# Pipelined graph network with GRU update and two-expert feed-forward over 16 graphs

A Trainium2 kernel in raw Bass, and a series of changes to it. Each change is traced through the code, then its result is given.

The kernel runs 16 graphs through a software pipeline: iteration g does the graph part of graph g, the tail of graph g-1 and the expert feed-forward of graph g-2, switched by `gnn`, `tail`, `ffn` and `more`. Iterations 0, 1, 2, 15, 16 and 17 are written out and the rest sit in a `Fori` loop. PE does the convolutions, distances, gates and expert products in PSUM banks such as `G0`, `G1`, `G2`, `M`, `C2` and `Y`. ACT applies activations and makes many of the float32r high parts, DVE makes other high parts, DVE and Pool make the low parts and the elementwise work, and SP moves data. Each engine runs its own instruction stream, and counting semaphores with per-graph thresholds order the streams against each other.

## The inputs

The reference program's inputs, by name, type and shape:

~~~text
x: float32 [16, 512, 128]
adj: float32 [16, 512, 512]
L0_gnn_w_se: float32 [3, 128]
L0_gnn_b_se: float32 [3]
L0_gnn_conv1_w: float32 [128, 128, 1]
L0_gnn_bn1_g: float32 [128]
L0_gnn_bn1_b: float32 [128]
L0_gnn_bn1_m: float32 [128]
L0_gnn_bn1_v: float32 [128]
L0_gnn_conv2_w: float32 [128, 128, 17]
L0_gnn_bn2_g: float32 [128]
L0_gnn_bn2_b: float32 [128]
L0_gnn_bn2_m: float32 [128]
L0_gnn_bn2_v: float32 [128]
L0_gnn_w_msg: float32 [128, 128]
L0_gnn_b_msg: float32 [128]
L0_gnn_w_ih: float32 [384, 256]
L0_gnn_b_ih: float32 [384]
L0_gnn_w_hh: float32 [384, 128]
L0_gnn_b_hh: float32 [384]
L0_ffn_gamma: float32 [128]
L0_ffn_beta: float32 [128]
L0_ffn_Wr: float32 [128, 8]
L0_ffn_br: float32 [8]
L0_ffn_W1: float32 [8, 128, 256]
L0_ffn_b1: float32 [8, 256]
L0_ffn_W2: float32 [8, 256, 128]
L0_ffn_b2: float32 [8, 128]
~~~

## The kernel

This version passes the check below. Parts that the changes do not touch are left out, as marked.

~~~python
from contextlib import ExitStack
import numpy as np
import concourse.bass as bass
from concourse import mybir
F32 = mybir.dt.float32
F32R = mybir.dt.float32r
U32 = mybir.dt.uint32
ALU = mybir.AluOpType
ACT = mybir.ActivationFunctionType
P = 128
GRAPHS = 16
NODES = 512
NT = NODES // P
TAPS = 17
PAD = TAPS // 2
SPACE = 3
S_ROWS = [0, SPACE, 2 * SPACE, 3 * SPACE, 64, 64 + SPACE, 96, 96 + SPACE]
EXPERTS = 8
HALVES = 2
EPS = 1e-5
LAG = 2
PARTS = 3
SLOTS = 4
RINGS = 3
SE, CONV1, MSG = 0, 1, 2
CONV_A = 3
TAPS_A = (TAPS + 1) // 2
CONV_B = CONV_A + TAPS_A
TAPS_B = TAPS // 2
IH = CONV_B + TAPS_B
HH = IH + 6
W1 = HH + 3
W2 = W1 + 16
BLOCKS = W2 + 16
CONV_S = BLOCKS
WCOLS = BLOCKS * P
HALF = NODES // 2
PADDED = NODES + 2 * PAD
(V_G1, V_G2, V_V1, V_V2, V_B1, V_B2, V_M1, V_M2, V_IH, V_HH, V_GAMMA, V_BETA, V_SE, V_EB1, V_BR, V_BM,
 V_WR) = (0, 1, 2, 3, 4, 5, 6, 7, 8, 11, 14, 15, 16, 17, 33, 33 + EXPERTS, 34 + EXPERTS)
VCOLS = V_WR + EXPERTS
D_SC1, D_SC2, D_BI1, D_BI2, D_R, D_Z = range(6)
C_ID = 0
C_GU = C_ID + P
C_GV = C_GU + 1
C_DU = C_GV + 1
C_DV = C_DU + 1
C_IOTA = C_DV + 1
C_HALF = C_IOTA + EXPERTS
CCOLS = C_HALF + NT
# ... lines 51 to 64 left out
def gnn_moe(nc, x, adj_t, weights, b2_rows, vectors, consts, w_rows, out):
# ... lines 66 to 68 left out
    with ExitStack() as ctx:
        def sb(name, shape, dt=F32):
            return ctx.enter_context(nc.sbuf_tensor(name, shape, dt))
        def under(name, shape, dt=F32):
            with nc.sbuf_tensor(name, shape, dt) as tensor:
                return tensor
        def bank(name):
            return ctx.enter_context(nc.psum_tensor(name, [P, 512], F32))
        def sem(name):
            return ctx.enter_context(nc.semaphore(name))
# ... lines 79 to 155 left out
        HB = (H0, H1)
        DIST = (G1, G2, G1, G2)
# ... lines 158 to 193 left out
        def hi(block, width=P):
            return w_hi[:, block * P:block * P + width]
        def lo(block, width=P):
            return w_lo[:, block * P:block * P + width]
        def is_graph(g, n):
            return isinstance(g, int) and g == n
        def wait_split(engine, f, n):
            if not is_graph(f, GRAPHS - 1):
                engine.wait_ge(hw_lo, 16 * f + n + 1)
            elif n % 2:
                engine.wait_ge(hw_lo_dve, n // 2 + 1)
            else:
                engine.wait_ge(hw_lo, 16 * f + n // 2 + 1)
        def hidden_bank(e, h, gnn):
            return (G1, C2)[h] if not gnn and e >= 2 and e % 2 == 0 else HB[h]
        def run(engine, iteration):
            iteration(0, True, False, False, True)
            iteration(1, True, True, False, True)
            iteration(2, True, True, True, True)
            with engine.Fori(3, GRAPHS - 1) as g:
                iteration(g, True, True, True, True)
            iteration(GRAPHS - 1, True, True, True, False)
            iteration(GRAPHS, False, True, True, False)
            iteration(GRAPHS + 1, False, False, True, False)
        block = ctx.enter_context(nc.Block())
        @block.sync
        def _(sp):
            def load(name):
                first, blocks, raw = parts[name]
                sp.dma_start(raw, weights[:, first * P:(first + blocks) * P]).then_inc(w_loaded[name], 16)
            sp.dma_start(x_ln[:], x_v[0]).then_inc(x_ln_loaded, 16)
            sp.dma_start(vec[:], vectors).then_inc(vec_loaded, 16)
            sp.dma_start(cst[:], consts).then_inc(cst_loaded, 16)
            for name in ("first", "conv_a", "conv_b"):
                load(name)
            sp.dma_start(b2_raw, b2_rows).then_inc(b2_loaded, 16)
            sp.dma_start(adj[:], adj_v[0]).then_inc(adj_loaded, 16)
            load("gates")
            load("w1")
            sp.wait_ge(w_lo_done["conv_a"], 1)
            sp.wait_ge(w_lo_done["conv_b"], 1)
            load("w2")
            def broadcast(f, e):
                sp.wait_ge(hw_f32, 16 * f + 2 * (e - 2) + 2)
                sp.dma_start(wb[:, e % 2, :], w_rows[e:e + 1, :].broadcast_to([P, NODES])).then_inc(wb_loaded[e % 2], 16)
            def iteration(g, gnn, tail, ffn, more):
                d, f = g - 1, g - 2
                if more:
                    sp.wait_ge(xl_ready, g + 1)
                    sp.dma_start(x_ln[:], x_v[g + 1]).then_inc(x_ln_loaded, 16)
                if ffn:
                    broadcast(f, 2)
                    broadcast(f, 3)
                if gnn:
                    if tail:
                        sp.wait_ge(x1_ready, d + 1)
                    sp.dma_start(x_res[:], x_v[g]).then_inc(x_res_loaded, 16)
                if ffn:
                    broadcast(f, 4)
                    broadcast(f, 5)
                if more:
                    sp.wait_ge(a_prod, NT * g + NT)
                    sp.dma_start(adj[:], adj_v[g + 1]).then_inc(adj_loaded, 16)
                if ffn:
                    broadcast(f, 6)
                    broadcast(f, 7)
                if tail:
                    sp.wait_ge(wT_f32, d + 1)
                    sp.dma_start(w_rows, wT).then_inc(w_stored, 16)
                    sp.wait_ge(w_stored, 16 * d + 16)
                    for e in range(2):
                        sp.dma_start(wb[:, e, :], w_rows[e:e + 1, :].broadcast_to([P, NODES])).then_inc(wb_loaded[e], 16)
                if ffn:
                    sp.wait_ge(final_done, f + 1)
                    sp.dma_start(out_v[f], o_s[:]).then_inc(out_stored, 16)
            run(sp, iteration)
            sp.wait_ge(out_stored, 16 * GRAPHS)
        @block.tensor
        def _(pe):
            ident = cst[:, C_ID:C_ID + P]
            def product(psum, w, rhs_h, rhs_l, start=True, stop=True):
                pe.matmul(psum, hi(w), rhs_h, start=start, stop=False)
                pe.matmul(psum, hi(w), rhs_l, start=False, stop=False)
                return pe.matmul(psum, lo(w), rhs_h, start=False, stop=stop)
            def transposes(psum, tile):
                for t in range(NT):
                    last = pe.transpose(psum[:, t * P:(t + 1) * P], tile[:, t * P:(t + 1) * P], ident)
                return last
            def flat(tile):
                return tile[:, :, :].rearrange("p t d -> p (t d)")
            def conv_sum(a, b):
                for i in range(a, b):
                    w = CONV_S + i if i < TAPS_B else CONV_A + i
                    last = product(C2[:, 0:HALF], w, cv_h[:, 2, i:i + HALF], cv_l[:, 2, i:i + HALF],
                                   start=(i == 0), stop=(i == TAPS_A - 1))
                if b == TAPS_A:
                    last.then_inc(pe_conv_s, 1)
            def conv_diff(a, b):
                for k in range(a, b):
                    h, i = divmod(k, TAPS_A)
                    last = product(C2[:, h * HALF:(h + 1) * HALF], CONV_A + k, cv_h[:, h, i:i + HALF],
                                   cv_l[:, h, i:i + HALF], start=(i == 0), stop=(k in (TAPS_A - 1, TAPS - 1)))
                if b == TAPS:
                    last.then_inc(pe_conv2, 1)
            def dist(j):
                pe.matmul(DIST[j][:], u_s[:, j * P:(j + 1) * P], v_s[:], start=True, stop=True).then_inc(pe_dist, 1)
            def hidden(f, e, gnn):
                before = 1 if gnn or e < 2 else 2
                for h in range(HALVES):
                    if e >= before and (gnn or e != 2):
                        pe.wait_ge(gelu_done, 16 * f + 2 * (e - before) + h + 1)
                    product(hidden_bank(e, h, gnn)[:], W1 + 2 * e + h, xnT_h[:], xnT_l[:]).then_inc(pe_h, 1)
            def normalized(d):
                pe.wait_ge(xn_ready, d + 1)
                transposes(G0, flat(xn)).then_inc(pe_xnT, 1)
            def second(f, e):
                if e == 0:
                    pe.wait_ge(wT_split, f + 1)
                    if not is_graph(f, 0):
                        pe.wait_ge(final_done, f)
                    pe.matmul(Y[:], b2_s[:], wT_s[:], start=True, stop=False)
                for h in range(HALVES):
                    wait_split(pe, f, 2 * e + h)
                    slot = (e % RINGS) * HALVES + h
                    last = product(Y[:], W2 + 2 * e + h, hw_h[:, slot, :], hw_l[:, slot, :], start=False,
                                   stop=(e == EXPERTS - 1 and h == 1))
                last.then_inc(pe_y, 1)
            def iteration(g, gnn, tail, ffn, more):
# ... lines 322 to 337 left out
                if tail:
                    pe.wait_ge(gru_step, 3 * d + 3)
                    transposes(G2, gr).then_inc(pe_outT, 1)
                if gnn:
                    conv_sum(5, TAPS_A)
                if ffn:
                    hidden(f, 2, gnn)
                    second(f, 0)
                if is_graph(g, 2):
                    pe.wait_ge(stacked, 1)
                if gnn:
                    pe.wait_ge(msg_f32, g + 1)
                    pe.wait_ge(h1_f32, g + 1)
                    for t in range(NT):
                        last = pe.transpose(M[:, t * P:(t + 1) * P], msg_f[:, t * P:(t + 1) * P], ident)
                    last.then_inc(pe_msgT, 1)
                if ffn:
                    hidden(f, 3, gnn)
                if gnn:
                    if is_graph(g, 0):
                        pe.wait_ge(w_lo_done["conv_b"], 1)
                    pe.wait_ge(both_f32, g + 1)
                    pe.wait_ge(diff_split, g + 1)
                    conv_diff(0, 4)
                if ffn:
                    second(f, 1)
                if gnn:
                    if is_graph(g, 0):
                        pe.wait_ge(rows_set, 1)
                    pe.wait_ge(uv_split, g + 1)
                    dist(0)
                    if tail:
                        pe.wait_ge(x1_ready, d + 1)
                    dist(1)
                    conv_diff(4, 7)
                if tail and gnn and ffn:
                    normalized(d)
                if gnn:
                    conv_diff(7, 10)
                if ffn:
                    hidden(f, 4, gnn)
                    second(f, 2)
                if tail and not gnn:
                    normalized(d)
                if gnn:
                    pe.wait_ge(exp_done, NT * g + 1)
                    dist(2)
                    pe.wait_ge(exp_done, NT * g + 2)
                    dist(3)
                if gnn:
                    conv_diff(10, TAPS)
                if ffn:
                    second(f, 3)
                    hidden(f, 5, gnn)
                if tail and not ffn:
                    normalized(d)
                if gnn:
                    if is_graph(g, 0):
                        pe.wait_ge(w_lo_done["gates"], 1)
                    pe.wait_ge(exp_done, NT * g + 3)
                    product(G1[:], HH + 1, xlT_h[:], xlT_l[:], stop=False)
                    pe.wait_ge(exp_done, NT * g + 4)
                    product(G2[:], HH, xlT_h[:], xlT_l[:], stop=False)
                if tail:
                    pe.wait_ge(xnT_f32, d + 1)
                if gnn:
                    for j in range(NT):
                        pe.wait_ge(a_split, NT * g + j + 1)
                        pe.matmul(G0[:], msg_h[:, j, :], a_h[:, j, :], start=(j == 0), stop=False)
                        pe.matmul(G0[:], msg_h[:, j, :], a_l[:, j, :], start=False, stop=False)
                        last = pe.matmul(G0[:], msg_l[:, j, :], a_h[:, j, :], start=False, stop=(j == NT - 1))
# ... lines 409 to 429 left out
                if tail:
# ... lines 431 to 433 left out
                    if is_graph(d, 0):
                        pe.wait_ge(zeroed, 2)
                    transposes(G2, flat(w_tok)).then_inc(pe_wT, 1)
                if gnn:
# ... lines 438 to 445 left out
                if gnn:
                    product(C2[:], IH + 2, xc_h[:], xc_l[:], stop=False)
                    product(C2[:], IH + 5, nm_h[:], nm_l[:], start=False).then_inc(pe_n, 1)
                if is_graph(g, 1):
                    pe.wait_ge(w_lo_done["w1"], 1)
                    pe.wait_ge(w_lo_done["w2"], 1)
# ... lines 452 to 455 left out
                    pe.wait_ge(xnT_split, d + 1)
                    hidden(d, 0, gnn)
                if ffn:
                    pe.wait_ge(y_copied, f + 1)
                    for t in range(NT):
                        last = pe.transpose(Y[:, t * P:(t + 1) * P], y_s[:, t * P:(t + 1) * P], ident)
                    last.then_inc(pe_yT, 1)
            pe.wait_ge(cst_loaded, 16)
            pe.wait_ge(vec_loaded, 16)
            pe.wait_ge(xl_ready, 1)
            transposes(M, flat(xl)).then_inc(pe_xT, 1)
            pe.wait_ge(w_lo_done["first"], 1)
            run(pe, iteration)
        @block.scalar
        def _(act):
            def operands_hi(g):
                act.wait_ge(s_f32, g + 1)
                nc.scalar.copy(u_s[0:96, :], s_f[0:96, :])
                nc.scalar.copy(v_s[0:64, :], s_f[0:64, :])
                nc.scalar.copy(v_s[96:P, :], s_f[96:P, :]).then_inc(uv_hi, 1)
            def w_hi_part(name):
                first, blocks, raw = parts[name]
                if name == "conv_s":
                    act.wait_ge(conv_summed, 1)
                else:
                    act.wait_ge(w_loaded[name], 16)
                nc.scalar.copy(w_hi[:, first * P:(first + blocks) * P], raw).then_inc(w_hi_done[name], 1)
            def gelu(f, e, gnn):
                for h in range(HALVES):
                    n = 2 * e + h
                    act.wait_ge(pe_h, 16 * f + n + 1)
                    if n >= SLOTS:
                        act.wait_ge(hw_f32, 16 * f + n - SLOTS + 1)
                    nc.scalar.activation(ge[:, n % SLOTS, :], hidden_bank(e, h, gnn)[:], ACT.Gelu,
                                         bias=vec[:, V_EB1 + n:V_EB1 + n + 1]).then_inc(gelu_done, 1)
            def hidden_hi(f, e):
                for h in range(HALVES):
                    n = 2 * e + h
                    act.wait_ge(hw_f32, 16 * f + n + 1)
                    if e >= RINGS and h == 0:
                        act.wait_ge(pe_y, EXPERTS * f + e - RINGS + 1)
                    nc.scalar.copy(hw_h[:, (e % RINGS) * HALVES + h, :], hw[:, n % SLOTS, :]).then_inc(hw_hi, 1)
            def iteration(g, gnn, tail, ffn, more):
                d, f = g - 1, g - 2
                if ffn:
                    gelu(f, 0, gnn)
                if gnn:
                    act.wait_ge(pe_conv1, g + 1)
                    nc.scalar.activation(h1[:, PAD:PAD + NODES], M[:], ACT.Relu, scale=dv[:, D_SC1:D_SC1 + 1],
                                         bias=dv[:, D_BI1:D_BI1 + 1]).then_inc(h1_f32, 1)
                    act.wait_ge(pe_s, g + 1)
                    nc.scalar.activation(s_f[0:64, :], G1[0:64, :], ACT.Identity, bias=vec[0:64, V_SE:V_SE + 1])
                    nc.scalar.activation(s_f[64:P, :], G1[64:P, :], ACT.Square,
                                         bias=vec[64:P, V_SE:V_SE + 1]).then_inc(s_f32, 1)
                if ffn:
                    gelu(f, 1, gnn)
                    hidden_hi(f, 0)
                if gnn:
                    act.wait_ge(pe_msg, g + 1)
                    nc.scalar.activation(msg_f, G0[:], ACT.Relu, bias=vec[:, V_BM:V_BM + 1]).then_inc(msg_f32, 1)
                    if not ffn:
                        operands_hi(g)
                if ffn:
                    hidden_hi(f, 1)
                if gnn:
                    act.wait_ge(pe_conv_s, g + 1)
                    nc.scalar.activation(both[:], C2[:, 0:HALF], ACT.Identity, scale=dv[:, D_SC2:D_SC2 + 1],
                                         bias=dv[:, D_BI2:D_BI2 + 1]).then_inc(both_f32, 1)
                if ffn:
                    gelu(f, 2, gnn)
                if gnn:
                    if ffn:
                        operands_hi(g)
                    act.wait_ge(pe_msgT, g + 1)
                    nc.scalar.copy(msg_h[:, :, :].rearrange("p t d -> p (t d)"), M[:]).then_inc(msg_hi, 1)
                if ffn:
                    hidden_hi(f, 2)
                    gelu(f, 3, gnn)
                if ffn:
                    hidden_hi(f, 3)
                if gnn:
                    for j in range(NT):
                        act.wait_ge(pe_dist, NT * g + j + 1)
                        nc.scalar.activation(ex[:, j, :], DIST[j][:], ACT.Exp, scale=2.0).then_inc(exp_done, 1)
                if is_graph(g, 0):
                    w_hi_part("w1")
                if is_graph(g, 1):
                    w_hi_part("w2")
                if ffn:
                    gelu(f, 4, gnn)
                if tail:
                    act.wait_ge(pe_xnT, d + 1)
                    nc.scalar.activation(xnT[:], G0[:], ACT.Identity, scale=vec[:, V_GAMMA:V_GAMMA + 1],
                                         bias=vec[:, V_BETA:V_BETA + 1]).then_inc(xnT_f32, 1)
# ... lines 550 to 552 left out
                if gnn:
                    act.wait_ge(xc_pre, g + 1)
                    nc.scalar.activation(xc_h[:], xc[:], ACT.Relu).then_inc(xc_hi, 1)
                if ffn:
                    hidden_hi(f, 5)
                if gnn:
                    act.wait_ge(pe_nmp, g + 1)
                    nc.scalar.copy(nm_h[:], G0[:]).then_inc(nmp_hi, 1)
                if ffn:
                    gelu(f, 6, gnn)
                if tail:
                    act.wait_ge(rt_step, ROUTER_STEPS * d + ROUTER_GAP)
                    nc.scalar.activation(gap_t[:], gap[:], ACT.Tanh, scale=0.5).then_inc(gap_tanh, 1)
                if ffn:
                    hidden_hi(f, 6)
                if gnn:
                    act.wait_ge(pe_r, g + 1)
                    nc.scalar.activation(tr[:], G2[:], ACT.Tanh, scale=0.5,
                                         bias=dv[:, D_R:D_R + 1]).then_inc(r_tanh, 1)
                    act.wait_ge(pe_z, g + 1)
                    nc.scalar.activation(tz[:], G1[:], ACT.Tanh, scale=0.5,
                                         bias=dv[:, D_Z:D_Z + 1]).then_inc(z_tanh, 1)
                if ffn:
                    gelu(f, 7, gnn)
                    hidden_hi(f, 7)
                if tail:
                    act.wait_ge(pe_wT, d + 1)
                    nc.scalar.copy(wT, G2[0:EXPERTS, :]).then_inc(wT_f32, 1)
                    nc.scalar.copy(wT_s[:], G2[:]).then_inc(wT_hi, 1)
                if more:
                    act.wait_ge(pe_xT, g + 2)
                    act.wait_ge(xlT_kept, g + 1)
                    nc.scalar.copy(xlT[:], M[:]).then_inc(xlT_f32, 1)
                if gnn:
                    act.wait_ge(gate_step, 3 * g + 3)
                    nc.scalar.activation(nn[:], tr[:], ACT.Tanh, bias=vec[:, V_IH + 2:V_IH + 3]).then_inc(n_tanh, 1)
                if ffn:
                    act.wait_ge(pe_y, EXPERTS * f + EXPERTS)
                    nc.scalar.copy(y_s, Y[:]).then_inc(y_copied, 1)
            w_hi_part("first")
            act.wait_ge(pe_xT, 1)
            nc.scalar.copy(xlT[:], M[:]).then_inc(xlT_f32, 1)
            for name in ("conv_s", "conv_a"):
                w_hi_part(name)
            act.wait_ge(b2_loaded, 16)
            nc.scalar.copy(b2_s[:], b2_raw).then_inc(b2_hi, 1)
            for name in ("conv_b", "gates"):
                w_hi_part(name)
            act.wait_ge(vec_loaded, 16)
            act.wait_ge(dv_step, 5)
            run(act, iteration)
        @block.gpsimd
        def _(pool):
            def w_lo_part(name):
                first, blocks, raw = parts[name]
                cols = slice(first * P, (first + blocks) * P)
                pool.wait_ge(w_hi_done[name], 1)
                nc.gpsimd.tensor_tensor(w_lo[:, cols], raw, w_hi[:, cols].bitcast(F32),
                                        ALU.subtract).then_inc(w_lo_done[name], 1)
            def iteration(g, gnn, tail, ffn, more):
                d, f = g - 1, g - 2
                def hidden_lo(e):
                    for h in range(1 if is_graph(f, GRAPHS - 1) else HALVES):
                        n = 2 * e + h
                        slot = (e % RINGS) * HALVES + h
                        pool.wait_ge(hw_hi, 16 * f + n + 1)
                        nc.gpsimd.tensor_tensor(hw_l[:, slot, :], hw[:, n % SLOTS, :],
                                                hw_h[:, slot, :].bitcast(F32), ALU.subtract).then_inc(hw_lo, 1)
                if ffn:
                    hidden_lo(0)
# ... lines 623 to 627 left out
                if gnn:
                    if tail:
                        pool.wait_ge(gru_step, 3 * d + 3)
                    pool.wait_ge(both_f32, g + 1)
                    pairs = "p (m h) -> p m h"
                    nc.gpsimd.tensor_tensor(xc[:].rearrange(pairs, h=2), xlT[:].rearrange(pairs, h=2),
                                            both[:].unsqueeze(2).broadcast_to([P, HALF, 2]),
                                            ALU.add).then_inc(xc_base, 1)
                if ffn:
                    hidden_lo(2)
# ... lines 638 to 642 left out
                if gnn:
                    for j in range(NT):
                        pool.wait_ge(a_hi, NT * g + j + 1)
                        nc.gpsimd.tensor_tensor(a_l[:, j, :], ex[:, j, :], a_h[:, j, :].bitcast(F32),
                                                ALU.subtract).then_inc(a_split, 1)
                if ffn:
                    hidden_lo(4)
# ... lines 650 to 656 left out
            nc.gpsimd.memset(h1[:, 0:PAD], 0.0)
            nc.gpsimd.memset(h1[:, PAD + NODES:], 0.0).then_inc(zeroed, 1)
            nc.gpsimd.memset(w_tok[:], 0.0).then_inc(zeroed, 1)
            pool.wait_ge(cst_loaded, 16)
            pool.wait_ge(dv_step, 1)
# ... lines 662 to 666 left out
            nc.gpsimd.tensor_tensor(parts["conv_s"][2], parts["conv_a"][2][:, 0:TAPS_B * P], parts["conv_b"][2],
                                    ALU.add).then_inc(conv_summed, 1)
            w_lo_part("conv_b")
            w_lo_part("gates")
            run(pool, iteration)
        @block.vector
        def _(dve):
            def w_lo_part(name):
                first, blocks, raw = parts[name]
                cols = slice(first * P, (first + blocks) * P)
                dve.wait_ge(w_hi_done[name], 1)
                nc.vector.tensor_tensor(w_lo[:, cols], raw, w_hi[:, cols].bitcast(F32),
                                        ALU.subtract).then_inc(w_lo_done[name], 1)
            def v2(tile):
                return tile[:, :, :].rearrange("p t d -> p (t d)")
            def split(src, dst_h, dst_l, hi_done, lo_done, g):
                nc.vector.tensor_copy(dst_h, src).then_inc(hi_done, 1)
                dve.wait_ge(hi_done, g + 1)
                nc.vector.tensor_tensor(dst_l, src, dst_h.bitcast(F32), ALU.subtract).then_inc(lo_done, 1)
            def stack(tile, src, pattern, a=0, b=P):
                return nc.vector.scalar_tensor_tensor(out=tile[a:b, :], in0=tile[a:b, :].bitcast(F32),
                                                      scalar=cst[a:b, pattern:pattern + 1], in1=src[a:b, :],
                                                      op0=ALU.mult, op1=ALU.add)
            def carry_wait():
                nc.vector.memset(spare[:], 0.0)
            def statistics(src, step, g, scale, bias):
                for t in range(NT):
                    last = nc.vector.bn_stats(st[:, t, :], src[:, t, :])
                last.then_inc(step, 1)
                dve.wait_ge(step, 3 * g + 1)
                carry_wait()
                for t in range(NT):
                    last = nc.vector.bn_aggr(mv[:, t, :], st[:, t, :])
                last.then_inc(step, 1)
                dve.wait_ge(step, 3 * g + 2)
                nc.vector.tensor_scalar(ve[:], mv[:, :, 1], scale, bias, ALU.mult, ALU.add).then_inc(step, 1)
            def normalize(dst, src, rstd_done, ready, g):
                dve.wait_ge(rstd_done, g + 1)
                for t in range(NT):
                    last = nc.vector.tensor_scalar(dst[:, t, :], src[:, t, :], mv[:, t, 0:1], rs[:, t:t + 1],
                                                   ALU.subtract, ALU.mult)
                last.then_inc(ready, 1)
            def router_steps(d):
                done = [0]
                def step(instruction):
                    done[0] += 1
                    instruction.then_inc(rt_step, 1)
                    dve.wait_ge(rt_step, ROUTER_STEPS * d + done[0])
                def choose():
# ... lines 716 to 722 left out
                    step(last)
                    nc.vector.tensor_tensor(gap[:], top[:, :, 0], top[:, :, 1], ALU.subtract).then_inc(rt_step, 1)
                    done[0] += 1
                    assert done[0] == ROUTER_GAP
# ... lines 727 to 730 left out
                def weights_of():
                    iota = cst[:, C_IOTA:C_IOTA + EXPERTS].unsqueeze(1).broadcast_to([P, NT * 2, EXPERTS])
                    hots = hot[:, :, :, :].rearrange("p t k e -> p (t k) e")
                    picks = pick[:, :, :].rearrange("p t k -> p (t k)").unsqueeze(2)
                    nc.vector.tensor_tensor(hots, iota, picks.broadcast_to([P, NT * 2, EXPERTS]), ALU.is_equal)
                    dve.wait_ge(gap_tanh, d + 1)
                    nc.vector.tensor_scalar(w12[:, :, 0], gap_t[:], 0.5, 0.5, ALU.mult, ALU.add)
                    step(nc.vector.tensor_scalar(w12[:, :, 1], gap_t[:], -0.5, 0.5, ALU.mult, ALU.add))
                    w12s = w12[:, :, :].rearrange("p t k -> p (t k)").unsqueeze(2)
                    step(nc.vector.tensor_tensor(hots, hots, w12s.broadcast_to([P, NT * 2, EXPERTS]), ALU.mult))
                    for r in range(4):
                        last = nc.vector.tensor_tensor(w_tok[:, :, 32 * r:32 * r + EXPERTS], hot[:, :, 0, :],
                                                       hot[:, :, 1, :], ALU.add)
                    step(last)
                    assert done[0] == ROUTER_STEPS
                return choose, weights_of
            def operands_lo(g):
                dve.wait_ge(uv_hi, g + 1)
                stack(u_s, s_f, C_DU, 0, 96)
                stack(v_s, s_f, C_DV, 0, 64)
                stack(v_s, s_f, C_DV, 96, P).then_inc(uv_split, 1)
            def gru(g):
                dve.wait_ge(n_tanh, g + 1)
                nc.vector.tensor_tensor(gr[:], xlT_keep[:], nn[:], ALU.subtract).then_inc(gru_step, 1)
                dve.wait_ge(z_tanh, g + 1)
                dve.wait_ge(gru_step, 3 * g + 1)
                nc.vector.scalar_tensor_tensor(out=gr[:], in0=tz[:], scalar=1.0, in1=gr[:], op0=ALU.add,
                                               op1=ALU.mult).then_inc(gru_step, 1)
                dve.wait_ge(gru_step, 3 * g + 2)
                nc.vector.scalar_tensor_tensor(out=gr[:], in0=gr[:], scalar=0.5, in1=nn[:], op0=ALU.mult,
                                               op1=ALU.add).then_inc(gru_step, 1)
            def weigh(f, e):
                for h in range(HALVES):
                    n = 2 * e + h
                    dve.wait_ge(gelu_done, 16 * f + n + 1)
                    if h == 0:
                        dve.wait_ge(wb_loaded[e % 2], 64 * f + 16 * (e // 2) + 16)
                    if n >= SLOTS:
                        wait_split(dve, f, n - SLOTS)
                    nc.vector.tensor_tensor(hw[:, n % SLOTS, :], ge[:, n % SLOTS, :], wb[:, e % 2, :],
                                            ALU.mult).then_inc(hw_f32, 1)
                if is_graph(f, GRAPHS - 1):
                    n = 2 * e + 1
                    slot = (e % RINGS) * HALVES + 1
                    dve.wait_ge(hw_hi, 16 * f + n + 1)
                    nc.vector.tensor_tensor(hw_l[:, slot, :], hw[:, n % SLOTS, :], hw_h[:, slot, :].bitcast(F32),
                                            ALU.subtract).then_inc(hw_lo_dve, 1)
            def iteration(g, gnn, tail, ffn, more):
                d, f = g - 1, g - 2
                def differences():
                    if tail and ffn:
                        dve.wait_ge(w_stored, 16 * f + 16)
                    nc.vector.tensor_tensor(diff[:, 0, :], h1[:, 0:PADDED:2], h1[:, 1:PADDED:2], ALU.subtract)
                    nc.vector.tensor_tensor(diff[:, 1, :], h1[:, 2:PADDED + 2:2], h1[:, 1:PADDED:2],
                                            ALU.subtract).then_inc(diff_f32, 1)
                    dve.wait_ge(diff_f32, g + 1)
                    split(diff[:], cv_h[:, 0:2, :], cv_l[:, 0:2, :], diff_hi, diff_split, g)
                if tail:
                    choose, weights_of = router_steps(d)
                if gnn:
                    dve.wait_ge(h1_f32, g + 1)
                    split(h1[:, 1:PADDED:2], cv_h[:, 2, :], cv_l[:, 2, :], odd_hi, odd_split, g)
                    if is_graph(g, 1):
                        gru(d)
                    if not ffn:
                        differences()
                        operands_lo(g)
                if ffn:
                    weigh(f, 0)
                    weigh(f, 1)
                if tail:
                    if ffn:
                        if not is_graph(f, 0):
                            dve.wait_ge(final_done, f)
                        nc.vector.tensor_copy(x1_keep[:], x1[:]).then_inc(x1_kept, 1)
                    dve.wait_ge(pe_outT, d + 1)
                    dve.wait_ge(x_res_loaded, 16 * d + 16)
                    if ffn:
                        dve.wait_ge(x1_kept, f + 1)
                    nc.vector.tensor_tensor(v2(x1), v2(x_res), G2[:], ALU.add).then_inc(x1_ready, 1)
                    dve.wait_ge(x1_ready, d + 1)
                    statistics(x1, ln2_step, d, 1.0 + EPS, EPS * EPS)
                if ffn:
                    if gnn:
                        differences()
                    weigh(f, 2)
                if gnn:
                    if ffn:
                        operands_lo(g)
                    dve.wait_ge(msg_hi, g + 1)
                    nc.vector.tensor_tensor(v2(msg_l), M[:], v2(msg_h).bitcast(F32),
                                            ALU.subtract).then_inc(msg_split, 1)
                if tail:
                    if ffn and not is_graph(f, 0):
                        dve.wait_ge(out_stored, 16 * f)
                    normalize(xn, x1, ln2_rstd, xn_ready, d)
                if ffn:
                    weigh(f, 3)
                if more:
                    dve.wait_ge(x_ln_loaded, 16 * g + 32)
                    statistics(x_ln, ln1_step, g + 1, 1.0, EPS)
                if gnn:
                    dve.wait_ge(adj_loaded, 16 * g + 16)
                    for j in range(NT):
                        dve.wait_ge(exp_done, NT * g + j + 1)
                        nc.vector.tensor_tensor(ex[:, j, :], ex[:, j, :], adj[:, j, :], ALU.mult).then_inc(a_prod, 1)
                        dve.wait_ge(a_prod, NT * g + j + 1)
                        nc.vector.tensor_copy(a_h[:, j, :], ex[:, j, :]).then_inc(a_hi, 1)
                        if j == 1 and more:
                            normalize(xl, x_ln, ln1_rstd, xl_ready, g + 1)
                    nc.vector.tensor_copy(xlT_keep[:], xlT[:]).then_inc(xlT_kept, 1)
                if ffn:
                    weigh(f, 4)
                if gnn:
# ... lines 845 to 847 left out
                    nc.vector.scalar_tensor_tensor(out=pairs, in0=C2[:].rearrange("p (h m) -> p m h", h=2),
                                                   scalar=dv[:, D_SC2:D_SC2 + 1], in1=pairs, op0=ALU.mult,
                                                   op1=ALU.add).then_inc(xc_pre, 1)
                if ffn:
                    weigh(f, 5)
                if gnn:
                    dve.wait_ge(xc_hi, g + 1)
                    nc.vector.scalar_tensor_tensor(out=xc_l[:], in0=xc[:], scalar=0.0, in1=xc_h[:].bitcast(F32),
                                                   op0=ALU.max, op1=ALU.subtract).then_inc(xc_split, 1)
                if tail:
                    choose()
                if gnn:
                    dve.wait_ge(nmp_hi, g + 1)
                    nc.vector.tensor_tensor(nm_l[:], G0[:], nm_h[:].bitcast(F32), ALU.subtract).then_inc(nmp_split, 1)
                if ffn:
                    weigh(f, 6)
                if tail:
                    weights_of()
                if gnn:
                    dve.wait_ge(r_tanh, g + 1)
                    nc.vector.tensor_scalar(tr[:], tr[:], 0.5, 0.5, ALU.mult, ALU.add).then_inc(gate_step, 1)
                if ffn:
                    weigh(f, 7)
                if tail:
                    if ffn:
                        dve.wait_ge(pe_h, 16 * f + 16)
                    split(xnT[:], xnT_h[:], xnT_l[:], xnT_hi, xnT_split, d)
                if tail:
                    dve.wait_ge(wT_hi, d + 1)
                    stack(wT_s, G2, C_GV).then_inc(wT_split, 1)
                if more:
                    dve.wait_ge(xlT_f32, g + 2)
                    split(xlT[:], xlT_h[:], xlT_l[:], xlT_hi, xlT_split, g + 1)
                if gnn:
                    dve.wait_ge(pe_n, g + 1)
                    dve.wait_ge(gate_step, 3 * g + 1)
                    nc.vector.scalar_tensor_tensor(out=tr[:], in0=G0[:], scalar=vec[:, V_HH + 2:V_HH + 3], in1=tr[:],
                                                   op0=ALU.add, op1=ALU.mult).then_inc(gate_step, 1)
                    dve.wait_ge(gate_step, 3 * g + 2)
                    nc.vector.tensor_tensor(tr[:], tr[:], C2[:], ALU.add).then_inc(gate_step, 1)
                if gnn and not is_graph(g, 0):
                    gru(g)
                if ffn:
                    dve.wait_ge(pe_yT, f + 1)
                    kept = x1_keep if tail else x1
                    if not tail:
                        dve.wait_ge(out_stored, 16 * f)
                    nc.vector.tensor_tensor(v2(o_s), v2(kept), Y[:], ALU.add).then_inc(final_done, 1)
            nc.vector.memset(u_s[96:P, :].bitcast(F32), -0.5)
            nc.vector.memset(v_s[64:96, :].bitcast(F32), -0.5).then_inc(rows_set, 1)
            dve.wait_ge(vec_loaded, 16)
            nc.vector.tensor_scalar(dv[:, 6:8], vec[:, V_V1:V_V2 + 1], EPS, None, ALU.add).then_inc(dv_step, 1)
            nc.vector.tensor_tensor(dv[:, D_R:D_Z + 1], vec[:, V_IH:V_IH + 2], vec[:, V_HH:V_HH + 2],
                                    ALU.add).then_inc(dv_step, 1)
            dve.wait_ge(dv_step, 2)
            nc.vector.tensor_scalar(dv[:, D_R:D_Z + 1], dv[:, D_R:D_Z + 1], 0.5, None, ALU.mult)
            dve.wait_ge(dv_pow, 1)
            nc.vector.tensor_tensor(dv[:, D_SC1:D_SC2 + 1], vec[:, V_G1:V_G2 + 1], dv[:, 6:8],
                                    ALU.mult).then_inc(dv_step, 1)
            dve.wait_ge(dv_step, 3)
            nc.vector.tensor_tensor(dv[:, D_BI1:D_BI2 + 1], vec[:, V_M1:V_M2 + 1], dv[:, D_SC1:D_SC2 + 1],
                                    ALU.mult).then_inc(dv_step, 1)
            dve.wait_ge(dv_step, 4)
            nc.vector.tensor_tensor(dv[:, D_BI1:D_BI2 + 1], vec[:, V_B1:V_B2 + 1], dv[:, D_BI1:D_BI2 + 1],
                                    ALU.subtract).then_inc(dv_step, 1)
            dve.wait_ge(cst_loaded, 16)
            dve.wait_ge(x_ln_loaded, 16)
# ... lines 915 to 921 left out
            dve.wait_ge(b2_hi, 1)
            stack(b2_s, b2_raw, C_GU).then_inc(stacked, 1)
            dve.wait_ge(zeroed, 1)
            run(dve, iteration)
ROUTER_GAP = 3
ROUTER_STEPS = 8
def kernel(**inputs):
# ... lines 929 to 935 left out
    def put(block, value):
        w[:value.shape[0], block * P:block * P + value.shape[1]] = value
# ... lines 938 to 981 left out
    args = [nc.dram_tensor(n, t.shape, F32, kind="ExternalInput").ap() for n, t in arrays.items()]
    w_rows = nc.dram_tensor("w_rows", (EXPERTS, NODES), F32, kind="Internal").ap()
    out = nc.dram_tensor("out", a["x"].shape, F32, kind="ExternalOutput").ap()
# ... lines 985 to 988 left out
~~~

## The check

Each version is built for the chip and then run in the instruction-level simulator with its race detector on. The run must end, and the outputs must be finite and agree with the reference within bounds. A version can fail by a data race (a PSUM bank conflict among them), a semaphore race, a deadlock, NaN or inf, wrong values, a read of memory that it has not written, or a refusal by the build. The simulator fills memory that was never written with NaN and refuses most reads of bytes that still belong to an earlier tile.

## Change 1, to the kernel above

~~~diff
--- before.py
+++ after.py
@@ -370,7 +370,7 @@
                         pe.wait_ge(x1_ready, d + 1)
                     dist(1)
                     conv_diff(4, 7)
-                if tail and gnn and ffn:
+                if tail and gnn:
                     normalized(d)
                 if gnn:
                     conv_diff(7, 10)
@@ -389,8 +389,6 @@
                 if ffn:
                     second(f, 3)
                     hidden(f, 5, gnn)
-                if tail and not ffn:
-                    normalized(d)
                 if gnn:
                     if is_graph(g, 0):
                         pe.wait_ge(w_lo_done["gates"], 1)
@@ -468,11 +466,6 @@
             run(pe, iteration)
         @block.scalar
         def _(act):
-            def operands_hi(g):
-                act.wait_ge(s_f32, g + 1)
-                nc.scalar.copy(u_s[0:96, :], s_f[0:96, :])
-                nc.scalar.copy(v_s[0:64, :], s_f[0:64, :])
-                nc.scalar.copy(v_s[96:P, :], s_f[96:P, :]).then_inc(uv_hi, 1)
             def w_hi_part(name):
                 first, blocks, raw = parts[name]
                 if name == "conv_s":
@@ -513,8 +506,6 @@
                 if gnn:
                     act.wait_ge(pe_msg, g + 1)
                     nc.scalar.activation(msg_f, G0[:], ACT.Relu, bias=vec[:, V_BM:V_BM + 1]).then_inc(msg_f32, 1)
-                    if not ffn:
-                        operands_hi(g)
                 if ffn:
                     hidden_hi(f, 1)
                 if gnn:
@@ -524,8 +515,10 @@
                 if ffn:
                     gelu(f, 2, gnn)
                 if gnn:
-                    if ffn:
-                        operands_hi(g)
+                    act.wait_ge(s_f32, g + 1)
+                    nc.scalar.copy(u_s[0:96, :], s_f[0:96, :])
+                    nc.scalar.copy(v_s[0:64, :], s_f[0:64, :])
+                    nc.scalar.copy(v_s[96:P, :], s_f[96:P, :]).then_inc(uv_hi, 1)
                     act.wait_ge(pe_msgT, g + 1)
                     nc.scalar.copy(msg_h[:, :, :].rearrange("p t d -> p (t d)"), M[:]).then_inc(msg_hi, 1)
                 if ffn:
@@ -790,11 +783,8 @@
                 if gnn:
                     dve.wait_ge(h1_f32, g + 1)
                     split(h1[:, 1:PADDED:2], cv_h[:, 2, :], cv_l[:, 2, :], odd_hi, odd_split, g)
-                    if is_graph(g, 1):
-                        gru(d)
                     if not ffn:
                         differences()
-                        operands_lo(g)
                 if ffn:
                     weigh(f, 0)
                     weigh(f, 1)
@@ -815,8 +805,10 @@
                         differences()
                     weigh(f, 2)
                 if gnn:
-                    if ffn:
-                        operands_lo(g)
+                    dve.wait_ge(uv_hi, g + 1)
+                    stack(u_s, s_f, C_DU, 0, 96)
+                    stack(v_s, s_f, C_DV, 0, 64)
+                    stack(v_s, s_f, C_DV, 96, P).then_inc(uv_split, 1)
                     dve.wait_ge(msg_hi, g + 1)
                     nc.vector.tensor_tensor(v2(msg_l), M[:], v2(msg_h).bitcast(F32),
                                             ALU.subtract).then_inc(msg_split, 1)
@@ -885,8 +877,16 @@
                                                    op0=ALU.add, op1=ALU.mult).then_inc(gate_step, 1)
                     dve.wait_ge(gate_step, 3 * g + 2)
                     nc.vector.tensor_tensor(tr[:], tr[:], C2[:], ALU.add).then_inc(gate_step, 1)
-                if gnn and not is_graph(g, 0):
-                    gru(g)
+                if gnn:
+                    dve.wait_ge(n_tanh, g + 1)
+                    nc.vector.tensor_tensor(gr[:], xlT_keep[:], nn[:], ALU.subtract).then_inc(gru_step, 1)
+                    dve.wait_ge(z_tanh, g + 1)
+                    dve.wait_ge(gru_step, 3 * g + 1)
+                    nc.vector.scalar_tensor_tensor(out=gr[:], in0=tz[:], scalar=1.0, in1=gr[:], op0=ALU.add,
+                                                   op1=ALU.mult).then_inc(gru_step, 1)
+                    dve.wait_ge(gru_step, 3 * g + 2)
+                    nc.vector.scalar_tensor_tensor(out=gr[:], in0=gr[:], scalar=0.5, in1=nn[:], op0=ALU.mult,
+                                                   op1=ALU.add).then_inc(gru_step, 1)
                 if ffn:
                     dve.wait_ge(pe_yT, f + 1)
                     kept = x1_keep if tail else x1
~~~

The change moves `normalized(d)` for the tail iteration without ffn to the earlier PE call, gives the `operands_hi` and `operands_lo` work one place each, and runs the `gru` steps at the end of every gnn iteration. Two things are to be checked: whether `xn_ready` can reach `d + 1` without work PE issues after that `normalized(d)`, and whether `n_tanh` and `z_tanh` can reach 1 before DVE leaves iteration 0.

`tail and gnn` holds in iterations 1 to 15 and `tail and not gnn` in 16, so each d gets one `normalized(d)`. Only iteration 1's call moves. Ahead of `xn_ready` there, DVE waits for `pe_outT` 1, `x_res_loaded` 16, `uv_hi` 2 and `msg_hi` 2. PE issues the `G2` transposes, `conv_sum(5, TAPS_A)` and the `pe_msgT` transposes behind these before `dist(0)`. The `ln2_rstd` wait in `normalize` stands behind the same PE position in iterations 2 to 15. PE has also waited for `msg_f32` 2, so ACT's read of `G0` is over. The wait is met by earlier work.

In iteration 0 DVE raises `gate_step` to 3, then waits for `n_tanh` 1. ACT's stream holds the `z_tanh` activation, the `xlT` copy whose `xlT_f32` DVE has already awaited, `act.wait_ge(gate_step, 3 * g + 3)` and the `nn` activation, all before iteration 1's `h1`. In the printed lines PE and Pool wait for `gru_step` only under `tail`, which is False here. Both counts reach 1, and `gru_step` reaches 3 for iteration 1.

Verdict: it passes the check.

Result: the version passed the check.

## Change 2, on top of change 1

This one passes the check and is taken as given; some later changes start from it.

~~~diff
--- before.py
+++ after.py
@@ -737,21 +737,6 @@
                     step(last)
                     assert done[0] == ROUTER_STEPS
                 return choose, weights_of
-            def operands_lo(g):
-                dve.wait_ge(uv_hi, g + 1)
-                stack(u_s, s_f, C_DU, 0, 96)
-                stack(v_s, s_f, C_DV, 0, 64)
-                stack(v_s, s_f, C_DV, 96, P).then_inc(uv_split, 1)
-            def gru(g):
-                dve.wait_ge(n_tanh, g + 1)
-                nc.vector.tensor_tensor(gr[:], xlT_keep[:], nn[:], ALU.subtract).then_inc(gru_step, 1)
-                dve.wait_ge(z_tanh, g + 1)
-                dve.wait_ge(gru_step, 3 * g + 1)
-                nc.vector.scalar_tensor_tensor(out=gr[:], in0=tz[:], scalar=1.0, in1=gr[:], op0=ALU.add,
-                                               op1=ALU.mult).then_inc(gru_step, 1)
-                dve.wait_ge(gru_step, 3 * g + 2)
-                nc.vector.scalar_tensor_tensor(out=gr[:], in0=gr[:], scalar=0.5, in1=nn[:], op0=ALU.mult,
-                                               op1=ALU.add).then_inc(gru_step, 1)
             def weigh(f, e):
                 for h in range(HALVES):
                     n = 2 * e + h
~~~

## Change 3, on top of change 2

~~~diff
--- before.py
+++ after.py
@@ -363,7 +363,7 @@
                     second(f, 1)
                 if gnn:
                     if is_graph(g, 0):
-                        pe.wait_ge(rows_set, 1)
+                        pe.wait_ge(zeroed, 2)
                     pe.wait_ge(uv_split, g + 1)
                     dist(0)
                     if tail:
~~~

The change makes PE, in graph 0 before `dist(0)`, wait for `zeroed` to reach 2 instead of `rows_set` to reach 1. Two things are to be checked: whether the DVE memsets of `u_s[96:P, :]` and `v_s[64:96, :]` are ordered before `dist(0)` by the remaining waits, and whether `zeroed` reaches 2 without needing work that PE issues after this wait.

DVE's first two printed instructions are the memsets of `u_s[96:P, :]` and `v_s[64:96, :]`, starting in quadrants 3 and 2. The next, `nc.vector.tensor_scalar(dv[:, 6:8]`, writes from quadrant 0. The Trainium skill's VectorE page holds an instruction whose output starts in another quadrant than the last output in that memory until every earlier Vector instruction has finished. By that page both memsets are therefore complete on the chip before `dv` is touched. `uv_split` is raised far later in the same queue, by the last `stack` of iteration 0, and PE still runs `pe.wait_ge(uv_split, g + 1)` before `dist(0)`. With `uv_split` at 1 all 128 rows of `u_s` and `v_s` are in place, without `rows_set`.

`zeroed` is raised by two Pool memsets, the end of `h1` and `w_tok`. Both stand ahead of `pool.wait_ge(cst_loaded, 16)` in Pool's start-up code, and neither has a wait in front of it in the printed lines there. Two increments of 1 make 2, and neither takes anything from PE. The new wait is met from start-up work alone.

Verdict: it passes the check.

Result: the version passed the check.

## Change 4, on top of change 2

~~~diff
--- before.py
+++ after.py
@@ -370,7 +370,7 @@
                         pe.wait_ge(x1_ready, d + 1)
                     dist(1)
                     conv_diff(4, 7)
-                if tail and gnn:
+                if tail and gnn and ffn:
                     normalized(d)
                 if gnn:
                     conv_diff(7, 10)
~~~

The change adds `ffn` to the condition on the `normalized(d)` call between `conv_diff(4, 7)` and `conv_diff(7, 10)`. Two things are to be checked: whether every tail iteration, with or without gnn and ffn, still reaches one `normalized(d)` so that `pe_xnT` gets to `d + 1`, and whether PE's wait on `xnT_f32` before the `G0` matmuls can be met in each.

The calls of `normalized(d)` in the version it starts from stand under `tail and gnn` and under `tail and not gnn`. With `ffn` added, the first covers iterations 2 to 15 and the second covers 16. Iteration 1 has `tail` and `gnn` True and `ffn` False, so it matches neither. Graph d = 0 gets no transposes, and `pe_xnT` is still 0 when iteration 1 ends on PE's list: 15 calls for 16 tail iterations.

In iteration 1 ACT passes its exponentials and the `w2` copy, then stops at `act.wait_ge(pe_xnT, d + 1)`, which asks for 1. The `xnT` activation behind that wait is the only printed raiser of `xnT_f32`. PE, past `dist(3)` and the `HH` products, stops at `pe.wait_ge(xnT_f32, d + 1)`, also for 1.

The next call that could raise `pe_xnT` is `normalized(1)` in iteration 2, behind PE's own parked wait. ACT waits for PE's transposes and PE waits for ACT's activation, so neither engine moves again and the run cannot end.

Verdict: it deadlocks.

Result: the version deadlocked.

~~~text
DeadlockException: Deadlock detected!
simulate(): machine quiescent with 30 timeline(s) still parked — deadlock:
  core 0 I-1969: parked on SemWait { wait: SyncWait { sync_type: semaphore, id: 138, ant_name: Some("pe_xnT"), wait_mode: sem_ge_imm, wait_value: Some(1), wait_reg: None }, receive_overhead_ns: 8 }
  core 0 I-1971: parked on DeviceAcquire { device: Engine { engine: Activation, component: WAIT_STAGE }, role: OTHER, parts: DeviceParts { mask: 65535, mode: 0 } }
  core 0 I-1973: parked on DeviceAcquire { device: Engine { engine: Activation, component: WAIT_STAGE }, role: OTHER, parts: DeviceParts { mask: 65535, mode: 0 } }
  core 0 I-1975: parked on DeviceAcquire { device: Engine { engine: Activation, component: WAIT_STAGE }, role: OTHER, parts: DeviceParts { mask: 65535, mode: 0 } }
[cut]
~~~

## Change 5, to the kernel above

~~~diff
--- before.py
+++ after.py
@@ -513,8 +513,6 @@
                 if gnn:
                     act.wait_ge(pe_msg, g + 1)
                     nc.scalar.activation(msg_f, G0[:], ACT.Relu, bias=vec[:, V_BM:V_BM + 1]).then_inc(msg_f32, 1)
-                    if not ffn:
-                        operands_hi(g)
                 if ffn:
                     hidden_hi(f, 1)
                 if gnn:
~~~

The change removes the call of `operands_hi(g)` that ACT makes after writing `msg_f` in gnn iterations without ffn. Two things are to be checked: whether `uv_hi` reaches `g + 1` in every gnn iteration for the wait in `operands_lo`, and whether `u_s` and `v_s` hold that graph's copies of `s_f` before `stack` and `dist` read them.

In the printed lines `uv_hi` is raised only inside `operands_hi`, once per call. The call left stands under `if ffn:`, and `ffn` is False in iterations 0 and 1. ACT raises `uv_hi` for the first time in iteration 2. DVE still calls `operands_lo(g)` under `if not ffn:`, and in iteration 0 its first line, `dve.wait_ge(uv_hi, g + 1)`, asks for 1 while the count is 0.

The copies into `u_s[0:96, :]` and `v_s` are missing too, but no engine gets to read them. DVE is parked in front of the first `stack`, so `uv_split` stays 0. PE finishes `conv_diff(0, 4)`, whose `diff_split` DVE raised before parking, and stops at `pe.wait_ge(uv_split, g + 1)`, ahead of `dist(0)`. ACT goes on through `both` and `msg_h` and stops at the wait for `pe_dist` 1.

The circle closes: ACT waits for PE's `dist(0)`, PE for DVE's `stack`, and DVE for an `operands_hi` that ACT holds two iterations further on. The run deadlocks in graph 0.

Verdict: it deadlocks.

Result: the version deadlocked.

~~~text
DeadlockException: Deadlock detected!
simulate(): machine quiescent with 68 timeline(s) still parked — deadlock:
  core 0 I-1922: parked on SemWait { wait: SyncWait { sync_type: semaphore, id: 144, ant_name: Some("pe_dist"), wait_mode: sem_ge_imm, wait_value: Some(1), wait_reg: None }, receive_overhead_ns: 8 }
  core 0 I-1924: parked on DeviceAcquire { device: Engine { engine: Activation, component: WAIT_STAGE }, role: OTHER, parts: DeviceParts { mask: 65535, mode: 0 } }
  core 0 I-1926: parked on DeviceAcquire { device: Engine { engine: Activation, component: WAIT_STAGE }, role: OTHER, parts: DeviceParts { mask: 65535, mode: 0 } }
  core 0 I-1928: parked on DeviceAcquire { device: Engine { engine: Activation, component: WAIT_STAGE }, role: OTHER, parts: DeviceParts { mask: 65535, mode: 0 } }
[cut]
~~~
